# A change to a kernel

A Trainium2 kernel in Tile. Each change is traced through the code before it is run; then its result is given, and at the end why.

## The inputs

From the reference program:

~~~python
kernel_name = 'mk_adj_preln_d2_adj_512_d5d6c1'
def setup_inputs(seed: int = 0):
    np.random.seed(seed)
    _w = jnp.asarray
    def _rec_inputs():
        import jax
        import jax.numpy as jnp
        _gk = jax.random.key(seed)
        x = -0.0002928 + 1 * jax.random.normal(jax.random.fold_in(_gk, 1), (64, 256, 512), jnp.float32)
        _w = (1.0 + jnp.arange(256, dtype=jnp.float32)) ** -0.5
        _w = _w / _w.mean()
        _pij = jnp.clip(0.0625 * _w[:, None] * _w[None, :], 0.0, 1.0)
        _a = jax.random.uniform(jax.random.fold_in(_gk, 2), (256, 256)) < _pij
        _af = _a.astype(jnp.float32)
        adj = _af
        return x, adj
    x, adj = _rec_inputs()
    def _L0_gnn_setup():
        import jax, jax.numpy as jnp
        import numpy as np
        B, N, D, H = (4, 2048, 512, 8)
        HD = D // H
        key = jax.random.key(seed)
        ks = jax.random.split(key, 10)
        x = jax.random.normal(ks[0], (B, N, D), dtype=jnp.float32)
        adj = (jax.random.uniform(ks[1], (N, N)) < 0.1).astype(jnp.float32)
        s = 1.0 / np.sqrt(D)
        Wq = jax.random.normal(ks[2], (D, D), dtype=jnp.float32) * s
        Wk = jax.random.normal(ks[3], (D, D), dtype=jnp.float32) * s
        Wv = jax.random.normal(ks[4], (D, D), dtype=jnp.float32) * s
        Wo = jax.random.normal(ks[5], (D, D), dtype=jnp.float32) * s
        bq = jnp.zeros((D,), jnp.float32)
        bk = jnp.zeros((D,), jnp.float32)
        bv = jnp.zeros((D,), jnp.float32)
        bo = jnp.zeros((D,), jnp.float32)
        return {'x': x, 'adj': adj, 'Wq': Wq, 'bq': bq, 'Wk': Wk, 'bk': bk, 'Wv': Wv, 'bv': bv, 'Wo': Wo, 'bo': bo}
    _L0_gnn_all = _L0_gnn_setup()
    _L0_gnn_in = {k: v for k, v in _L0_gnn_all.items() if k in ('Wq', 'bq', 'Wk', 'bk', 'Wv', 'bv', 'Wo', 'bo', )}
    del _L0_gnn_all
    def _L1_gnn_setup():
        import jax, jax.numpy as jnp
        import numpy as np
        ALPHA = 0.2
        key = jax.random.key(seed)
        k0, k1, k2, k3 = jax.random.split(key, 4)
        B, N, C, F = (64, 1024, 512, 512)
        x = jax.random.normal(k0, (B, N, C), dtype=jnp.float32)
        W = jax.random.normal(k1, (C, F), dtype=jnp.float32) * (1.414 / np.sqrt(C + F))
        a = jax.random.normal(k2, (2 * F, 1), dtype=jnp.float32) * (1.414 / np.sqrt(2 * F + 1))
        beta = jnp.ones((1,), dtype=jnp.float32)
        mask = (jax.random.uniform(k3, (N, N)) < 0.3).astype(jnp.float32)
        return {'x': x, 'W': W, 'a': a, 'beta': beta, 'mask': mask}
    _L1_gnn_all = _L1_gnn_setup()
    _L1_gnn_in = {k: v for k, v in _L1_gnn_all.items() if k in ('W', 'a', 'beta', )}
    del _L1_gnn_all
    return {
        "x": x,
        "adj": adj,
        "L0_gnn_Wq": _L0_gnn_in["Wq"],
        "L0_gnn_bq": _L0_gnn_in["bq"],
        "L0_gnn_Wk": _L0_gnn_in["Wk"],
        "L0_gnn_bk": _L0_gnn_in["bk"],
        "L0_gnn_Wv": _L0_gnn_in["Wv"],
        "L0_gnn_bv": _L0_gnn_in["bv"],
        "L0_gnn_Wo": _L0_gnn_in["Wo"],
        "L0_gnn_bo": _L0_gnn_in["bo"],
        "L1_gnn_W": _L1_gnn_in["W"],
        "L1_gnn_a": _L1_gnn_in["a"],
        "L1_gnn_beta": _L1_gnn_in["beta"],
    }
~~~

## The kernel

This version passes the check below. Parts that the changes do not touch are left out, as marked.

~~~python
from contextlib import ExitStack
import concourse.bass as bass
import concourse.tile as tile
from concourse import mybir
from concourse.masks import make_identity
from concourse._compat import with_exitstack
F32 = mybir.dt.float32
I32 = mybir.dt.int32
AF = mybir.ActivationFunctionType
ALU = mybir.AluOpType
AX = mybir.AxisListType
ENG = mybir.EngineType
PSUM = bass.MemoryType.PSUM
P = 128
EPS = 1e-5
ALPHA = 0.2
SAFE = 1.0e30
@with_exitstack
def kernel_body(ctx: ExitStack, tc: tile.TileContext, x, adj, wq, bq, wk, bk, wv, bv, wo, bo, w, a, beta, out):
    nc = tc.nc
    B, N, D = x.shape
    H = 8
    HD = D // H
    HH = HD // 2
    NT = N // P
    DC = D // P
    QSCALE = 1.0 / 8.0
    NP = B // 2
    assert HD == 64 and N == 256 and D == 512 and B % 2 == 0
    const = ctx.enter_context(tc.tile_pool(name="const", bufs=1))
    pools = {}
    def sb(shape, tag, name, bufs=2):
        return pools["sb"].tile(shape, F32, tag=tag, name=name, bufs=bufs)
    BUFS = {"set": 13, "qk": 8, "v": 4, "pt": 4, "y": 4, "xr": 4, "e": 2, "eT": 2, "m": 2, "c": 3, "u": 4}
    def blk(tag, name):
        return sb([P, 2, N], tag, name, BUFS[tag])
    def bank(name):
        return pools["ps"].tile([P, 512], F32, tag="ps", name=name, bufs=8)
    def two(ps):
        return ps.rearrange("p (j n) -> p j n", j=2)
    main = ExitStack()
    pools["sb"] = main.enter_context(tc.tile_pool(name="sb", bufs=1))
    pools["ps"] = main.enter_context(tc.tile_pool(name="ps", bufs=1, space=PSUM))
    XT, A, QK, V, PT, PP, OT, XR, Y, H2, SC, ATT, ET = ({} for _ in range(13))
    def load(p):
        for g in (2 * p, 2 * p + 1):
            for t in range(NT):
                XT[g, t] = sb([P, D], "xt", f"x_{g}_{t}", 4)
                nc.sync.dma_start(XT[g, t], x[g, t * P:(t + 1) * P, :])
    load(0)
    ident = const.tile([P, P], F32, name="ident")
    make_identity(nc, ident)
    ones = const.tile([P, P], F32, name="ones")
    nc.gpsimd.memset(ones, 1.0)
    mhalf = const.tile([P, 2 * NT], F32, name="mhalf")
    nc.gpsimd.memset(mhalf, -0.5)
    acc = const.tile([P, N], F32, name="acc")
    nc.gpsimd.memset(acc, 0.0)
    gsums = const.tile([P, B * NT], F32, name="gsums")
# ... lines 60 to 63 left out
    def weight(name, src, permuted=False):
        raw = const.tile([P, 3, 2, N], F32, name=f"{name}_b")
        b12 = blk("set", f"{name}_b12")
        tt = const.tile([P, 4, 2, N], F32, name=f"{name}_t")
        for dst, r, f in ((raw[:, 0], 0, 0), (raw[:, 1], 1, 0), (b12, 0, 1), (raw[:, 2], 1, 1)):
            if permuted:
                for i in range(4):
                    nc.sync.dma_start(dst[i * HH:(i + 1) * HH], wo_rows(src)[r, i, :, :, f * N:(f + 1) * N])
            else:
                nc.sync.dma_start(dst, rows_in_order(src)[r, :, :, f * N:(f + 1) * N])
        b11, b21, b22 = (raw[:, i] for i in range(3))
        t1, t2, t3, t4 = (tt[:, i] for i in range(4))
        nc.vector.tensor_tensor(t1, b12, b11, ALU.subtract)
        nc.vector.tensor_tensor(t2, b22, t1, ALU.subtract)
        nc.vector.tensor_tensor(t3, b12, b22, ALU.subtract)
        nc.vector.tensor_tensor(t4, b21, t2, ALU.subtract)
        return {1: b11, 2: b21, 3: b22, 4: t4, 5: t1, 6: t2, 7: t3}, b12
    def column(name, src):
        t = const.tile([P, DC], F32, name=name)
# ... lines 83 to 85 left out
    WQ, _ = weight("wq", wq)
    WK, _ = weight("wk", wk)
    bq_sb = column("bq", bq)
    bk_sb = column("bk", bk)
    adj_sb = const.tile([P, NT, N], F32, name="adj_sb")
    nc.sync.dma_start(adj_sb, adj.rearrange("(t p) k -> p t k", p=P))
    WV, _ = weight("wv", wv)
    betai = const.tile([P, 3 * P], F32, name="betai")
    war = const.tile([P, 2, D], F32, name="war")
    maskT = const.tile([P, NT, N], F32, name="maskT")
    bo2 = const.tile([P, D], F32, name="bo2")
    def masks():
        m = blk("e", "mask")
        nc.vector.tensor_scalar(m, adj_sb, -1.0, 1.0, ALU.mult, ALU.add)
        nc.scalar.activation(m, m, AF.Exp, scale=-1.0e9)
        ps = bank("maskt")
        for k in range(NT):
            for t in range(NT):
                nc.tensor.transpose(ps[:, k * N + t * P:k * N + (t + 1) * P], m[:, t, k * P:(k + 1) * P], ident)
        nc.vector.tensor_copy(maskT, ps)
    def along(ps, cols):
        for c, col in enumerate(cols):
            nc.tensor.transpose(ps[:, c * P:(c + 1) * P], col.to_broadcast([P, P]), ident)
    def project_b():
        WO, b12 = weight("wo", wo, True)
        nc.sync.dma_start(bo2, bo.partition_broadcast(P))
        bvc = sb([P, DC], "bvc", "bvc", 1)
        with nc.allow_non_contiguous_dma(reason="a bias, once"):
            bv_v = bv.rearrange("(q i s d) -> i d q s", q=2, i=4, s=2, d=HH)
            for i in range(4):
                for q in range(2):
                    nc.sync.dma_start(bvc[i * HH:(i + 1) * HH, 2 * q:2 * q + 2], bv_v[i, :, q, :])
        ps = bank("pbo")
        for c in range(DC):
            cb = sb([P, P], "rec", f"bvb_{c}")
            nc.vector.tensor_scalar(cb, ones, bvc[:, c:c + 1], None, ALU.mult)
            for f in range(2):
                b = ((WO[1], b12), (WO[2], WO[3]))[c // 2][f]
                nc.tensor.matmul(ps[:, f * N:(f + 1) * N], cb, b[:, c % 2, :], start=(c == 0 and f == 0),
                                 stop=(c == DC - 1), skip_group_check=True)
        nc.vector.scalar_tensor_tensor(bo2, bo2, -1.0, ps, op0=ALU.add, op1=ALU.add)
        return WO
    def project_a():
        WW, b12 = weight("w", w)
        bt = sb([P, 1], "bt", "beta", 1)
        nc.sync.dma_start(bt, beta.partition_broadcast(P))
        nc.gpsimd.memset(betai, 0.0)
        nc.vector.tensor_scalar(betai[:, P:2 * P], ident, bt, None, ALU.mult)
        wa = sb([P, 2, DC, 2], "wa", "wa", 1)
        for j in range(2):
            aj = sb([P, D], "xr", f"a_{j}", BUFS["xr"])
            nc.sync.dma_start(aj, a[j * D:(j + 1) * D, 0].partition_broadcast(P))
            for c in range(DC):
                for f in range(2):
                    b = ((WW[1], b12), (WW[2], WW[3]))[c // 2][f]
                    prod = sb([P, N], "rec", f"prod_{j}_{c}_{f}")
                    nc.vector.scalar_tensor_tensor(prod, b[:, c % 2, :], 1.0, aj[:, f * N:(f + 1) * N], op0=ALU.mult,
                                                   op1=ALU.mult, accum_out=wa[:, j, c, f:f + 1])
        nc.vector.tensor_tensor(wa[:, :, :, 0], wa[:, :, :, 0], wa[:, :, :, 1], ALU.add)
        for j in range(2):
            ps = bank(f"pwa_{j}")
            along(ps, [wa[:, j, c, 0:1] for c in range(DC)])
            nc.vector.tensor_copy(war[:, j, :], ps)
        return WW
    MV = {}
    def stats(key, n, i, f, src):
        if key not in MV:
            MV[key] = (sb([P, n, 2, 6], f"st{n}", f"st_{key}"), sb([P, n, 2], f"mv{n}", f"mv_{key}"))
        nc.vector.bn_stats(MV[key][0][:, i, f, :], src)
    def scales(key, pieces):
        st, mv = MV.pop(key)
        n = mv.shape[1]
        for i in range(n):
            nc.vector.bn_aggr(mv[:, i, :], st[:, i, :pieces, :])
        rstd = sb([P, n], f"rstd{n}", f"rstd_{key}")
        mr = sb([P, n], f"mr{n}", f"mr_{key}")
        nc.gpsimd.tensor_scalar(rstd, mv[:, :, 1], EPS, 1.0, ALU.add, ALU.mult)
        nc.gpsimd.tensor_tensor(rstd, rstd, mhalf[:, :n], ALU.pow)
        nc.gpsimd.tensor_tensor(mr, mv[:, :, 0], rstd, ALU.mult)
        return rstd, mr
    def minus(mr, key):
        n = mr.shape[1]
        nmr = sb([P, n], f"nmr{n}", f"nmr_{key}")
        nc.scalar.mul(nmr, mr, -1.0)
        return nmr
    class Unit:
        def __init__(self, name, mm):
            self.name, self.mm = name, mm
        def p(self, i):
            if i in (2, 3):
                self.mm(i, self.a if i == 2 else self.b, False)
                return
            ps = bank(f"{self.name}_p{i}")
            setattr(self, {1: "a", 4: "d", 5: "b", 6: "k", 7: "k"}[i], ps)
            self.mm(i, ps, True)
            if i == 1:
                self.u2 = blk("u", f"{self.name}_u2")
                nc.scalar.copy(self.u2, two(ps))
            if i == 6:
                nc.vector.tensor_tensor(self.u2, two(ps), self.u2, ALU.add)
            if i == 7:
                self.u3 = blk("u", f"{self.name}_u3")
                nc.vector.tensor_tensor(self.u3, two(ps), self.u2, ALU.add)
    class Nothing:
        def __getattr__(self, name):
            return lambda *args: None
    def blocks(key, name):
        s = A[key] = {"name": name}
        return s
    def combine_31(s, a21, a22):
# ... lines 196 to 198 left out
        a22(s[5], ALU.add, s["a21"])
    def combine_2(s):
        s[6] = blk("set", f"s2_{s['name']}")
        nc.vector.tensor_tensor(s[6], s[5], s[1], ALU.subtract)
    def combine_4(s):
        s[3] = blk("set", f"s4_{s['name']}")
        nc.vector.tensor_tensor(s[3], s[2], s[6], ALU.subtract)
    BLOCK = (1, 2, "a21", 4)
    def x_stats(p, i):
        stats(f"x{p}", 2 * NT, i, 0, XT[2 * p + i // NT, i % NT])
    def x_normal(p, sc, i):
        xt = XT[2 * p + i // NT, i % NT]
        nc.scalar.activation(xt, xt, AF.Identity, bias=sc[1][:, i:i + 1], scale=sc[0][:, i:i + 1])
    def x_t(p):
        s = blocks(("h", p), f"h{p}")
        pss = {}
        for gi in range(2):
            g = 2 * p + gi
            for half in range(2):
                ps = pss[gi, half] = bank(f"tr_{g}_{half}")
                for c in range(2):
                    for t in range(NT):
                        f0 = (2 * half + c) * P
                        nc.tensor.transpose(ps[:, c * N + t * P:c * N + (t + 1) * P], XT[g, t][:, f0:f0 + P], ident)
                dst = blk("set", f"h_{g}_{half}")
                nc.scalar.activation(dst, two(ps), AF.Relu)
                s[BLOCK[2 * gi + half]] = dst
        def relu_of(ps):
            return lambda dst, op, other: nc.vector.scalar_tensor_tensor(dst, two(ps), 0.0, other, op0=ALU.max, op1=op)
        combine_31(s, relu_of(pss[1, 0]), relu_of(pss[1, 1]))
        for g in (2 * p, 2 * p + 1):
            for t in range(NT):
                XT.pop((g, t))
# ... lines 232 to 241 left out
        def new(self, gi, fh):
            d = 2 * fh + self.ft
            dst = QK[2 * self.pair + gi, d] = blk("qk", f"qk_{2 * self.pair + gi}_{d}")
            return dst, (bq_sb[:, d:d + 1], bk_sb[:, d:d + 1])
        def put11(self):
            dst, bias = self.new(0, 0)
            for j in range(2):
                nc.scalar.activation(dst[:, j, :], self.a[:, j * N:(j + 1) * N], AF.Identity, bias=bias[j])
# ... lines 250 to 254 left out
        def put2(self):
            self.put(1, 1, self.b, self.u3)
            self.put(1, 0, self.d, self.u3)
        def put12(self):
            self.put(0, 1, self.b, self.u2)
# ... lines 260 to 270 left out
        def new(self, gi, fh):
            dst = V[2 * self.pair + gi, fh] = blk("v", f"v_{2 * self.pair + gi}_{fh}")
            return dst
        def put11(self):
            nc.scalar.copy(self.new(0, 0), two(self.a))
        def put2(self):
            nc.vector.tensor_tensor(self.new(1, 1), two(self.b), self.u3, ALU.add)
            nc.vector.tensor_tensor(self.new(1, 0), two(self.d), self.u3, ALU.add)
        def put12(self):
            nc.vector.tensor_tensor(self.new(0, 1), two(self.b), self.u2, ALU.add)
    def scores(b, q, between=None):
        pss = [bank(f"sc_{b}_{q}_{i}") for i in range(4)]
        for pair in range(2):
            qk = QK.pop((b, 2 * q + pair))
            for k in range(NT):
                for h in range(2):
                    hs = slice(h * HD, (h + 1) * HD)
                    nc.tensor.matmul(pss[2 * pair + h][:, k * N:(k + 1) * N], qk[hs, 1, k * P:(k + 1) * P],
                                     qk[hs, 0, :], start=True, stop=True)
        for i in range(4):
            pt = PT[b, q, i] = blk("pt", f"pt_{b}_{q}_{i}")
            nc.scalar.activation(pt, two(pss[i]), AF.Exp, scale=QSCALE)
            nc.gpsimd.tensor_tensor(pt, pt, maskT, ALU.mult)
            pp = PP[b, q, i] = sb([P, N], "pp", f"pp_{b}_{q}_{i}", 4)
            nc.gpsimd.tensor_tensor(pp, pt[:, 0, :], pt[:, 1, :], ALU.add)
            if between and i in between:
                between[i]()
    def weigh(v, pts, name):
        ps = bank(f"av_{name}")
# ... lines 300 to 306 left out
    def values(b, q):
        ps = weigh(V.pop((b, q)), [PT.pop((b, q, i)) for i in range(4)], f"{b}_{q}")
        sums = bank(f"sm_{b}_{q}")
        for i in range(4):
            nc.tensor.matmul(sums[i * HH:(i + 1) * HH, :N], ones[:, :HH], PP.pop((b, q, i)), start=True, stop=True)
        rec = sb([P, N], "rec", f"rec_{b}_{q}")
        nc.vector.reciprocal(rec, sums[:, :N])
        nc.vector.tensor_tensor(acc, sums[:, :N], acc, ALU.add)
        OT[b, q] = blk("set", f"oT_{b}_{q}")
        nc.vector.tensor_tensor(OT[b, q], two(ps), rec.unsqueeze(1).to_broadcast([P, 2, N]), ALU.mult)
        return lambda: nc.gpsimd.tensor_tensor(acc, acc, rec, ALU.add)
    def o_blocks(p):
        s = blocks(("o", p), f"o{p}")
        for i, (gi, q) in zip(BLOCK, ((0, 0), (0, 1), (1, 0), (1, 1))):
            s[i] = OT.pop((2 * p + gi, q))
        def of(src):
            return lambda dst, op, other: nc.gpsimd.tensor_tensor(dst, src, other, op)
        combine_31(s, of(s["a21"]), of(s[4]))
    def residual(p, gi, fh):
        g = 2 * p + gi
        r = XR[g, fh] = blk("xr", f"xr_{g}_{fh}")
        nc.sync.dma_start(r, x[g].rearrange("(t p) c -> p t c", p=P)[:, :, fh * N:(fh + 1) * N])
        nc.gpsimd.tensor_tensor(r, r, bo2[:, fh * N:(fh + 1) * N].unsqueeze(1).to_broadcast([P, 2, N]), ALU.add)
    class UnitO(Unit):
# ... lines 331 to 333 left out
        def new(self, gi, fh):
            g = 2 * self.pair + gi
            y = Y[g, fh] = blk("y", f"y_{g}_{fh}")
            return y, XR.pop((g, fh))
        def put11(self):
            y, r = self.new(0, 0)
            nc.vector.tensor_tensor(y, two(self.a), r, ALU.add)
        def put(self, gi, fh, ps, u):
            y, r = self.new(gi, fh)
            nc.vector.tensor_tensor(y, two(ps), u, ALU.add)
            nc.vector.tensor_tensor(y, y, r, ALU.add)
        def put_in(self, gi, fh, ps, u):
            y, r = self.new(gi, fh)
            nc.vector.tensor_tensor(two(ps), two(ps), u, ALU.add)
            nc.vector.tensor_tensor(y, two(ps), r, ALU.add)
        def put2(self):
            self.put(1, 1, self.b, self.u3)
            self.put_in(1, 0, self.d, self.u3)
        def put12(self):
            self.put_in(0, 1, self.b, self.u2)
    def y_stats(g, fh):
        for t in range(NT):
            stats(f"y{g}", NT, t, fh, Y[g, fh][:, t, :])
    def normal(g, rstd, mr):
        nmr = minus(mr, f"y{g}")
        h2 = H2[g] = sb([P, NT, D], "h2", f"h2_{g}")
        SC[g] = sb([P, NT, 2], "s12", f"s12_{g}", 3)
        for t in range(NT):
            for f in range(2):
                nc.scalar.activation(h2[:, t, f * N:(f + 1) * N], Y[g, f][:, t, :], AF.Relu, bias=nmr[:, t:t + 1],
                                     scale=rstd[:, t:t + 1])
    def node_sums(g, t):
        for j in range(2):
            pr = sb([P, D], "c", f"pr_{g}_{t}_{j}", BUFS["c"])
            nc.vector.scalar_tensor_tensor(pr, H2[g][:, t, :], 1.0, war[:, j, :], op0=ALU.mult, op1=ALU.mult,
                                           accum_out=SC[g][:, t, j:j + 1])
    def gat_scores(g):
        sc = SC.pop(g)
        ps = bank(f"pe_{g}")
        along(ps, [sc[:, t, 1:2] for t in range(NT)])
        e = ATT[g] = blk("e", f"e_{g}")
        for t in range(NT):
            nc.vector.scalar_tensor_tensor(e[:, t, :], ps[:, :N], sc[:, t, 0:1], adj_sb[:, t, :], op0=ALU.add,
                                           op1=ALU.mult)
        nc.vector.scalar_tensor_tensor(e, e, ALPHA, e, op0=ALU.mult, op1=ALU.max)
    def gat_exp(g):
        for t in range(NT):
            i = NT * g + t
            nc.scalar.activation(ATT[g][:, t, :], ATT[g][:, t, :], AF.Exp, accum_out=gsums[:, i:i + 1])
    def gat_divide(e, sums, name):
        rec = sb([P, NT], "grec", f"grec_{name}", 3)
        nc.vector.reciprocal(rec, sums)
        for t in range(NT):
            nc.vector.scalar_tensor_tensor(e[:, t, :], e[:, t, :], rec[:, t:t + 1],
                                           betai[:, (1 - t) * P:(3 - t) * P], op0=ALU.mult, op1=ALU.add)
    def gat_t(g):
        e = ATT.pop(g)
        ET[g] = blk("eT", f"eT_{g}")
        ps = bank(f"at_{g}")
        for k in range(NT):
            for t in range(NT):
                nc.tensor.transpose(ps[:, k * N + t * P:k * N + (t + 1) * P], e[:, t, k * P:(k + 1) * P], ident)
        nc.scalar.copy(ET[g], two(ps))
    def gat_z(p):
        s = blocks(("z", p), f"z{p}")
        pss = {}
        for gi in range(2):
            g = 2 * p + gi
            h2, eT = H2.pop(g), ET.pop(g)
            for half in range(2):
                ps = pss[gi, half] = bank(f"pz_{g}_{half}")
                for f in range(2):
                    fs = slice((2 * half + f) * P, (2 * half + f + 1) * P)
                    for k in range(NT):
                        nc.tensor.matmul(ps[:, f * N:(f + 1) * N], h2[:, k, fs], eT[:, k, :],
                                         start=(k == 0), stop=(k == NT - 1))
                dst = blk("set", f"z_{g}_{half}")
                nc.scalar.copy(dst, two(ps))
                s[BLOCK[2 * gi + half]] = dst
        def of(ps):
            return lambda dst, op, other: nc.vector.tensor_tensor(dst, two(ps), other, op)
        combine_31(s, of(pss[1, 0]), of(pss[1, 1]))
    class UnitW(Unit):
        def __init__(self, p):
            self.pair, self.o = p, {}
            super().__init__(f"w_{p}", nodes_mm(A.pop(("z", p)), WW))
        def elu(self, gi, fh, src, o=None):
            g = 2 * self.pair + gi
            m = blk("m", f"m_{g}_{fh}")
            nc.scalar.activation(m, src, AF.Relu, scale=-1.0)
            nc.scalar.activation(m, m, AF.Exp, scale=-1.0)
            o = o or blk("c", f"o_{g}_{fh}")
            nc.vector.scalar_tensor_tensor(o, src, 0.0, Y.pop((g, fh)), op0=ALU.max, op1=ALU.add)
            self.o[gi, fh] = (o, m)
        def finish(self, gi, fh, eng):
            g = 2 * self.pair + gi
            o, m = self.o[gi, fh]
            eng.tensor_tensor(o, o, m, ALU.add)
            nc.sync.dma_start(out[g].rearrange("(t p) c -> p t c", p=P)[:, :, fh * N:(fh + 1) * N], o)
        def put11(self):
            self.elu(0, 0, two(self.a))
        def put2(self):
            c = blk("c", f"o_{2 * self.pair + 1}_1")
            nc.vector.tensor_tensor(c, two(self.b), self.u3, ALU.add)
            nc.vector.tensor_tensor(two(self.d), two(self.d), self.u3, ALU.add)
            self.elu(1, 1, c, c)
            self.elu(1, 0, two(self.d))
        def put12(self):
            nc.vector.tensor_tensor(two(self.b), two(self.b), self.u2, ALU.add)
            self.elu(0, 1, two(self.b))
    def whole(u):
        for i in (1, 4, 6, 2):
            u.p(i)
        u.put11()
        u.p(7)
        u.p(5)
        u.put2()
    with tc.manual_schedule(engines={ENG.PE}):
        for i in range(2 * NT):
            x_stats(0, i)
        sc = scales("x0", 1)
        sc = sc[0], minus(sc[1], "x0")
        for i in range(2 * NT):
            x_normal(0, sc, i)
        x_t(0)
        s = A["h", 0]
        combine_2(s)
        combine_4(s)
        load(1)
        ua, ub, uv = UnitQK(0, 0), UnitQK(0, 1), UnitV(0)
        whole(ua)
        ub.p(1)
        ua.p(3)
        ua.put12()
        for i in (4, 6, 2):
            ub.p(i)
        ub.put11()
        ub.p(7)
        ub.p(5)
        ub.put2()
        masks()
        ub.p(3)
        ub.put12()
        scores(0, 0)
        whole(uv)
        WO = project_b()
        uv.p(3)
        uv.put12()
        A.pop(("h", 0))
        WW = None
        with tc.manual_schedule(engines={ENG.DVE, ENG.Activation, ENG.Pool}):
            nothing = Nothing()
            for p in range(NP + 2):
                now, nxt, prev, last = p < NP, p + 1 < NP, 0 <= p - 1 < NP, 0 <= p - 2 < NP
                g0, g1 = 2 * p, 2 * p + 1
                b0, b1 = g0 - 2, g1 - 2
                add = None
                if now and p > 0:
                    scores(g0, 0)
                uw = UnitW(p - 2) if last else nothing
                uw.p(1)
                if nxt:
                    x_stats(p + 1, 0)
                    x_stats(p + 1, 1)
                uw.p(4)
                if nxt:
                    x_stats(p + 1, 2)
                    x_stats(p + 1, 3)
                uw.p(6)
                uw.p(2)
                uw.put11()
                uw.p(7)
                uw.p(5)
                uw.put2()
                uw.finish(0, 0, nc.gpsimd)
                if nxt:
                    xsc = scales(f"x{p + 1}", 1)
                if prev:
                    o_blocks(p - 1)
                if now:
                    add = values(g0, 0)
                    scores(g0, 1, {1: add})
                if p == 0:
                    WW = project_a()
                uw.p(3)
                if prev:
                    combine_2(A["o", p - 1])
                if nxt:
                    xsc = xsc[0], minus(xsc[1], f"x{p + 1}")
                    x_normal(p + 1, xsc, 0)
                    x_normal(p + 1, xsc, 1)
                uo = UnitO(p - 1) if prev else nothing
                uo.p(1)
                uw.finish(1, 1, nc.vector)
                uw.put12()
                uw.finish(1, 0, nc.vector)
                if nxt:
                    x_normal(p + 1, xsc, 2)
                    x_normal(p + 1, xsc, 3)
                uo.p(4)
                if prev:
                    combine_4(A["o", p - 1])
                uo.p(6)
                uw.finish(0, 1, nc.vector)
                uo.p(2)
                uo.put11()
                if nxt:
                    x_t(p + 1)
                if p + 2 < NP:
                    load(p + 2)
                uo.p(7)
                if nxt:
                    combine_2(A["h", p + 1])
                if prev:
                    y_stats(b0, 0)
                uo.p(5)
                uo.put2()
                A.pop(("o", p - 1), None)
                if now:
                    add = values(g0, 1)
                def scales_1():
                    add()
                    if prev:
                        S1[0] = scales(f"y{b1}", 2)
                def scales_0():
                    if prev:
                        S1[1] = scales(f"y{b0}", 2)
                S1 = {}
                if prev:
                    y_stats(b1, 1)
                    y_stats(b1, 0)
                if nxt:
                    combine_4(A["h", p + 1])
                uo.p(3)
                uo.put12()
                if prev:
                    y_stats(b0, 1)
                if now:
                    scores(g1, 0, {1: scales_1, 3: scales_0})
                elif prev:
                    S1[0] = scales(f"y{b1}", 2)
                    S1[1] = scales(f"y{b0}", 2)
                ua, ub, uv = (UnitQK(p + 1, 0), UnitQK(p + 1, 1), UnitV(p + 1)) if nxt else (nothing,) * 3
                ua.p(1)
                ua.p(4)
                if prev:
                    normal(b1, *S1[0])
                ua.p(6)
                if prev:
                    node_sums(b1, 0)
                    node_sums(b1, 1)
                ua.p(2)
                ua.put11()
                if prev:
                    normal(b0, *S1[1])
                ua.p(7)
                if prev:
                    node_sums(b0, 0)
                ua.p(5)
                ua.put2()
                if now:
                    add = values(g1, 0)
                    scores(g1, 1, {1: add})
                if prev:
                    node_sums(b0, 1)
                ua.p(3)
                ua.put12()
                ub.p(1)
                if prev:
                    gat_scores(b1)
                    gat_scores(b0)
                ub.p(4)
                if prev:
                    gat_exp(b1)
                    gat_exp(b0)
                ub.p(6)
                ub.p(2)
                ub.put11()
                ub.p(7)
                if prev:
                    for g in (b1, b0):
                        gat_divide(ATT[g], gsums[:, NT * g:NT * (g + 1)], g)
                ub.p(5)
                ub.put2()
                if now:
                    values(g1, 1)()
                uv.p(1)
                if prev:
                    gat_t(b1)
                    gat_t(b0)
                ub.p(3)
                ub.put12()
                uv.p(4)
                uv.p(6)
                uv.p(2)
                uv.put11()
                if now:
                    for gi, fh in ((0, 0), (1, 1), (1, 0), (0, 1)):
                        residual(p, gi, fh)
                uv.p(7)
                uv.p(5)
                uv.put2()
                if prev:
                    gat_z(p - 1)
                uv.p(3)
                uv.put12()
                if prev:
                    combine_2(A["z", p - 1])
                    combine_4(A["z", p - 1])
                A.pop(("h", p + 1), None)
    def shifted_scores(g):
        gat_scores(g)
        e = ATT[g]
        nmax = sb([P, NT], "gmax", f"gmax_{g}", 3)
        ssum = sb([P, NT], "gsum", f"gsum_{g}", 3)
        nc.vector.tensor_reduce(nmax, e, AX.X, ALU.max, negate=True)
        for t in range(NT):
            nc.scalar.activation(e[:, t, :], e[:, t, :], AF.Exp, bias=nmax[:, t:t + 1],
                                 accum_out=ssum[:, t:t + 1])
        gat_divide(e, ssum, g)
# ... lines 654 to 656 left out
        ok = sb([P, N], "rec", f"ok_{j}")
# ... lines 658 to 660 left out
    ps = bank("count")
    nc.tensor.matmul(ps[:1, :3], ones[:, :1], bad, start=True, stop=True)
    count = const.tile([1, 1], F32, name="count_f")
    nc.vector.tensor_reduce(count, ps[:1, :3], AX.X, ALU.add)
    flag = const.tile([1, 1], I32, name="flag")
    nc.vector.tensor_copy(flag, count)
    main.close()
    def general(src, dst, W, mask):
# ... lines 669 to 673 left out
        rstd, mr = scales("fx", 1)
        nmr = minus(mr, "fx")
# ... lines 676 to 683 left out
        qk = []
# ... lines 685 to 735 left out
        for f in range(2):
            y_stats("f", f)
        normal("f", *scales("yf", 2))
# ... lines 739 to 763 left out
    with tc.If(again > 0):
        with ExitStack() as st:
            pools["sb"] = st.enter_context(tc.tile_pool(name="fsb", bufs=1))
            pools["ps"] = st.enter_context(tc.tile_pool(name="fps", bufs=1, space=PSUM))
            W = []
# ... lines 769 to 783 left out
_INS = ['x', 'adj', 'L0_gnn_Wq', 'L0_gnn_bq', 'L0_gnn_Wk', 'L0_gnn_bk', 'L0_gnn_Wv', 'L0_gnn_bv',
        'L0_gnn_Wo', 'L0_gnn_bo', 'L1_gnn_W', 'L1_gnn_a', 'L1_gnn_beta']
_OUTS = [((64, 256, 512), 'float32')]
def kernel(**inputs):
# ... lines 788 to 793 left out
    arrays, args = {}, []
    for name in _INS:
        a = _np.ascontiguousarray(inputs[name])
        arrays[f"in_{name}_dram"] = a
        args.append(nc.dram_tensor(f"in_{name}_dram", a.shape, _mybir.dt.from_np(a.dtype), kind="ExternalInput").ap())
    for i, (shape, dtype) in enumerate(_OUTS):
        dt = _mybir.dt.from_np(_np.dtype(dtype))
        args.append(nc.dram_tensor(f"out_{i}_dram", shape, dt, kind="ExternalOutput").ap())
# ... lines 802 to 807 left out
~~~

## The check

Each version is built for the chip and then run in the instruction-level simulator with its race detector on. The run must end, and the outputs must be finite and agree with the reference within bounds. A version can fail by a data race, a semaphore race, a deadlock, NaN or inf, wrong values, a read of memory that it has not written, or a refusal by the build. The simulator fills memory that was never written with NaN and refuses most reads of bytes that still belong to an earlier tile. Tile gives a tile its slot at its first write; tiles of one tag take their slots in the order in which the code first writes them, while other ready work may be reordered; a deadlock over slots is found when the kernel is built.

## Change 1, to the kernel above

~~~diff
--- before.py
+++ after.py
@@ -26,7 +26,7 @@
     DC = D // P
     QSCALE = 1.0 / 8.0
     NP = B // 2
-    assert HD == 64 and N == 256 and D == 512 and B % 2 == 0
+    assert HD == 64 and N == 256 and D == 512 and B % 2 == 0 and NP > 4
     const = ctx.enter_context(tc.tile_pool(name="const", bufs=1))
     pools = {}
     def sb(shape, tag, name, bufs=2):
@@ -126,27 +126,34 @@
         nc.vector.scalar_tensor_tensor(bo2, bo2, -1.0, ps, op0=ALU.add, op1=ALU.add)
         return WO
     def project_a():
-        WW, b12 = weight("w", w)
+        blocks_w, b12 = weight("w", w)
+        WW.update(blocks_w)
         bt = sb([P, 1], "bt", "beta", 1)
         nc.sync.dma_start(bt, beta.partition_broadcast(P))
-        nc.gpsimd.memset(betai, 0.0)
-        nc.vector.tensor_scalar(betai[:, P:2 * P], ident, bt, None, ALU.mult)
         wa = sb([P, 2, DC, 2], "wa", "wa", 1)
+        aj = []
         for j in range(2):
-            aj = sb([P, D], "xr", f"a_{j}", BUFS["xr"])
-            nc.sync.dma_start(aj, a[j * D:(j + 1) * D, 0].partition_broadcast(P))
-            for c in range(DC):
-                for f in range(2):
-                    b = ((WW[1], b12), (WW[2], WW[3]))[c // 2][f]
-                    prod = sb([P, N], "rec", f"prod_{j}_{c}_{f}")
-                    nc.vector.scalar_tensor_tensor(prod, b[:, c % 2, :], 1.0, aj[:, f * N:(f + 1) * N], op0=ALU.mult,
-                                                   op1=ALU.mult, accum_out=wa[:, j, c, f:f + 1])
-        nc.vector.tensor_tensor(wa[:, :, :, 0], wa[:, :, :, 0], wa[:, :, :, 1], ALU.add)
-        for j in range(2):
-            ps = bank(f"pwa_{j}")
-            along(ps, [wa[:, j, c, 0:1] for c in range(DC)])
-            nc.vector.tensor_copy(war[:, j, :], ps)
-        return WW
+            aj.append(sb([P, D], "xr", f"a_{j}", BUFS["xr"]))
+            nc.sync.dma_start(aj[j], a[j * D:(j + 1) * D, 0].partition_broadcast(P))
+        def part(n):
+            if n < 4:
+                j = n // 2
+                for c in (2 * (n % 2), 2 * (n % 2) + 1):
+                    for f in range(2):
+                        b = ((WW[1], b12), (WW[2], WW[3]))[c // 2][f]
+                        prod = sb([P, N], "rec", f"prod_{j}_{c}_{f}")
+                        nc.vector.scalar_tensor_tensor(prod, b[:, c % 2, :], 1.0, aj[j][:, f * N:(f + 1) * N],
+                                                       op0=ALU.mult, op1=ALU.mult, accum_out=wa[:, j, c, f:f + 1])
+            elif n == 4:
+                nc.vector.tensor_tensor(wa[:, :, :, 0], wa[:, :, :, 0], wa[:, :, :, 1], ALU.add)
+                nc.gpsimd.memset(betai, 0.0)
+                nc.vector.tensor_scalar(betai[:, P:2 * P], ident, bt, None, ALU.mult)
+            else:
+                for j in range(2):
+                    ps = bank(f"pwa_{j}")
+                    along(ps, [wa[:, j, c, 0:1] for c in range(DC)])
+                    nc.vector.tensor_copy(war[:, j, :], ps)
+        return part
     MV = {}
     def stats(key, n, i, f, src):
         if key not in MV:
@@ -186,9 +193,6 @@
             if i == 7:
                 self.u3 = blk("u", f"{self.name}_u3")
                 nc.vector.tensor_tensor(self.u3, two(ps), self.u2, ALU.add)
-    class Nothing:
-        def __getattr__(self, name):
-            return lambda *args: None
     def blocks(key, name):
         s = A[key] = {"name": name}
         return s
@@ -351,11 +355,10 @@
             self.put_in(1, 0, self.d, self.u3)
         def put12(self):
             self.put_in(0, 1, self.b, self.u2)
-    def y_stats(g, fh):
-        for t in range(NT):
-            stats(f"y{g}", NT, t, fh, Y[g, fh][:, t, :])
-    def normal(g, rstd, mr):
-        nmr = minus(mr, f"y{g}")
+    def y_stats(key, n, i, g, fh):
+        for t in range(NT):
+            stats(f"y{key}", n, i + t, fh, Y[g, fh][:, t, :])
+    def normal(g, rstd, nmr):
         h2 = H2[g] = sb([P, NT, D], "h2", f"h2_{g}")
         SC[g] = sb([P, NT, 2], "s12", f"s12_{g}", 3)
         for t in range(NT):
@@ -441,206 +444,364 @@
         def put12(self):
             nc.vector.tensor_tensor(two(self.b), two(self.b), self.u2, ALU.add)
             self.elu(0, 1, two(self.b))
-    def whole(u):
-        for i in (1, 4, 6, 2):
+    def products(u, *which):
+        for i in which:
             u.p(i)
-        u.put11()
-        u.p(7)
-        u.p(5)
-        u.put2()
-    with tc.manual_schedule(engines={ENG.PE}):
+            if i == 2:
+                u.put11()
+            if i == 5:
+                u.put2()
+            if i == 3:
+                u.put12()
+    SCALE = {}
+    def x_scales(p):
+        SCALE["x", p] = scales(f"x{p}", 1)
+    def x_normals(p, *which):
+        if 0 in which:
+            rstd, mr = SCALE["x", p]
+            SCALE["x", p] = rstd, minus(mr, f"x{p}")
+        for i in which:
+            x_normal(p, SCALE["x", p], i)
+    def y_stats_0(p):
+        y_stats(p, 2 * NT, 0, 2 * p, 0)
+    def y_stats_1(p):
+        y_stats(p, 2 * NT, NT, 2 * p + 1, 1)
+        y_stats(p, 2 * NT, NT, 2 * p + 1, 0)
+    def y_stats_2(p):
+        y_stats(p, 2 * NT, 0, 2 * p, 1)
+    def y_scales(p):
+        SCALE["y", p] = scales(f"y{p}", 2)
+    def y_normal(p, gi):
+        if gi == 1:
+            rstd, mr = SCALE["y", p]
+            SCALE["y", p] = rstd, minus(mr, f"y{p}")
+        normal(2 * p + gi, *(c[:, NT * gi:NT * (gi + 1)] for c in SCALE["y", p]))
+    def y_sums(p, gi, *which):
+        for t in which:
+            node_sums(2 * p + gi, t)
+    def divide(p):
+        for g in (2 * p + 1, 2 * p):
+            gat_divide(ATT[g], gsums[:, NT * g:NT * (g + 1)], g)
+    def residuals(p):
+        for gi, fh in ((0, 0), (1, 1), (1, 0), (0, 1)):
+            residual(p, gi, fh)
+    def combine_24(s):
+        combine_2(s)
+        combine_4(s)
+    def start():
         for i in range(2 * NT):
             x_stats(0, i)
-        sc = scales("x0", 1)
-        sc = sc[0], minus(sc[1], "x0")
-        for i in range(2 * NT):
-            x_normal(0, sc, i)
+        x_scales(0)
+        x_normals(0, *range(2 * NT))
         x_t(0)
-        s = A["h", 0]
-        combine_2(s)
-        combine_4(s)
+        combine_24(A["h", 0])
         load(1)
         ua, ub, uv = UnitQK(0, 0), UnitQK(0, 1), UnitV(0)
-        whole(ua)
+        products(ua, 1, 4, 6, 2, 7, 5)
         ub.p(1)
-        ua.p(3)
-        ua.put12()
-        for i in (4, 6, 2):
-            ub.p(i)
-        ub.put11()
-        ub.p(7)
-        ub.p(5)
-        ub.put2()
+        products(ua, 3)
+        products(ub, 4, 6, 2, 7, 5)
         masks()
-        ub.p(3)
-        ub.put12()
+        products(ub, 3)
         scores(0, 0)
-        whole(uv)
-        WO = project_b()
-        uv.p(3)
-        uv.put12()
-        A.pop(("h", 0))
-        WW = None
+        products(uv, 1, 4, 6, 2, 7, 5)
+        wo_blocks = project_b()
+        products(uv, 3)
+        return wo_blocks
+    def first():
+        for i in range(2 * NT):
+            x_stats(1, i)
+        x_scales(1)
+        add = values(0, 0)
+        scores(0, 1, {1: add})
+        x_normals(1, *range(2 * NT))
+        x_t(1)
+        load(2)
+        s = A["h", 1]
+        ua, ub, uv = UnitQK(1, 0), UnitQK(1, 1), UnitV(1)
+        ua.p(1)
+        combine_24(s)
+        products(ua, 4, 6)
+        prods = project_a()
+        prods(0)
+        products(ua, 2, 7)
+        add = values(0, 1)
+        prods(1)
+        scores(1, 0, {1: add})
+        products(ua, 5)
+        ub.p(1)
+        prods(2)
+        products(ub, 4)
+        products(ua, 3)
+        products(ub, 6, 2)
+        prods(3)
+        add = values(1, 0)
+        scores(1, 1, {1: add})
+        products(ub, 7, 5)
+        uv.p(1)
+        products(ub, 3)
+        prods(4)
+        products(uv, 4)
+        for i in range(2 * NT):
+            x_stats(2, i)
+        values(1, 1)()
+        o_blocks(0)
+        x_scales(2)
+        products(uv, 6)
+        combine_2(A["o", 0])
+        products(uv, 2)
+        x_normals(2, *range(2 * NT))
+        products(uv, 7)
+        combine_4(A["o", 0])
+        products(uv, 5)
+        residuals(0)
+        prods(5)
+        return uv
+    def second(uv):
+        p = 1
+        scores(2, 0)
+        products(uv, 3)
+        uo = UnitO(0)
+        products(uo, 1, 4, 6, 2)
+        x_t(2)
+        load(3)
+        products(uo, 7)
+        combine_2(A["h", 2])
+        y_stats_0(0)
+        products(uo, 5)
+        add = values(2, 0)
+        y_stats_1(0)
+        combine_4(A["h", 2])
+        ua, ub, uv = UnitQK(2, 0), UnitQK(2, 1), UnitV(2)
+        products(uo, 3)
+        y_stats_2(0)
+        scores(2, 1, {1: lambda: (add(), y_scales(0))})
+        ua.p(1)
+        products(ua, 4)
+        y_normal(0, 1)
+        products(ua, 6, 2)
+        y_normal(0, 0)
+        products(ua, 7)
+        y_sums(0, 1, 0, 1)
+        add = values(2, 1)
+        scores(3, 0, {1: add})
+        products(ua, 5)
+        ub.p(1)
+        y_sums(0, 0, 0)
+        products(ub, 4)
+        products(ua, 3)
+        products(ub, 6, 2)
+        y_sums(0, 0, 1)
+        add = values(3, 0)
+        scores(3, 1, {1: add})
+        gat_scores(1)
+        gat_scores(0)
+        products(ub, 7)
+        gat_exp(1)
+        gat_exp(0)
+        products(ub, 5)
+        uv.p(1)
+        products(ub, 3)
+        divide(0)
+        products(uv, 4)
+        gat_t(1)
+        gat_t(0)
+        values(3, 1)()
+        products(uv, 6, 2)
+        residuals(1)
+        products(uv, 7, 5)
+        gat_z(0)
+        products(uv, 3)
+        combine_24(A["z", 0])
+    def round(p, v):
+        g0, g1 = 2 * p, 2 * p + 1
+        scores(g0, 0)
+        uw = UnitW(p - 2)
+        uw.p(1)
+        x_stats(p + 1, 0)
+        x_stats(p + 1, 1)
+        uw.p(4)
+        x_stats(p + 1, 2)
+        x_stats(p + 1, 3)
+        products(uw, 6, 2, 7, 5)
+        uw.finish(0, 0, nc.gpsimd)
+        x_scales(p + 1)
+        o_blocks(p - 1)
+        add = values(g0, 0)
+        scores(g0, 1, {1: add})
+        uw.p(3)
+        combine_2(A["o", p - 1])
+        x_normals(p + 1, 0, 1)
+        uo = UnitO(p - 1)
+        uo.p(1)
+        uw.finish(1, 1, nc.vector)
+        uw.put12()
+        uw.finish(1, 0, nc.vector)
+        x_normals(p + 1, 2, 3)
+        uo.p(4)
+        combine_4(A["o", p - 1])
+        uo.p(6)
+        uw.finish(0, 1, nc.vector)
+        products(uo, 2)
+        x_t(p + 1)
+        if p + 2 < NP:
+            load(p + 2)
+        uo.p(7)
+        combine_2(A["h", p + 1])
+        y_stats_0(p - 1)
+        products(uo, 5)
+        add = values(g0, 1)
+        y_stats_1(p - 1)
+        combine_4(A["h", p + 1])
+        products(uo, 3)
+        y_stats_2(p - 1)
+        scores(g1, 0, {1: lambda: (add(), y_scales(p - 1))})
+        ua, ub = UnitQK(p + 1, 0), UnitQK(p + 1, 1)
+        products(ua, 1, 4)
+        y_normal(p - 1, 1)
+        products(ua, 6)
+        y_sums(p - 1, 1, 0, 1)
+        products(ua, 2)
+        y_normal(p - 1, 0)
+        products(ua, 7, 5)
+        y_sums(p - 1, 0, 0)
+        add = values(g1, 0)
+        scores(g1, 1, {1: add})
+        products(ua, 3)
+        y_sums(p - 1, 0, 1)
+        products(ub, 1)
+        gat_scores(g1 - 2)
+        products(ub, 4)
+        gat_exp(g1 - 2)
+        gat_scores(g0 - 2)
+        products(ub, 6)
+        gat_exp(g0 - 2)
+        products(ub, 2, 7)
+        divide(p - 1)
+        products(ub, 5)
+        if not v:
+            gat_t(g1 - 2)
+            gat_t(g0 - 2)
+        values(g1, 1)()
+        uv = UnitV(p + 1)
+        if v:
+            uv.p(1)
+            gat_t(g1 - 2)
+            gat_t(g0 - 2)
+        products(ub, 3)
+        if v:
+            products(uv, 4, 6, 2)
+        residuals(p)
+        if v:
+            products(uv, 7, 5)
+        gat_z(p - 1)
+        if v:
+            products(uv, 3)
+        combine_24(A["z", p - 1])
+        return uv
+    def last(uv):
+        p = NP - 1
+        g0, g1 = 2 * p, 2 * p + 1
+        scores(g0, 0)
+        products(uv, 1, 4, 6, 2, 7)
+        o_blocks(p - 1)
+        products(uv, 5)
+        add = values(g0, 0)
+        combine_24(A["o", p - 1])
+        scores(g0, 1, {1: add})
+        products(uv, 3)
+        uo = UnitO(p - 1)
+        products(uo, 1, 4, 6, 2, 7)
+        add = values(g0, 1)
+        y_stats_0(p - 1)
+        scores(g1, 0, {1: add})
+        products(uo, 5)
+        y_stats_1(p - 1)
+        uw = UnitW(p - 2)
+        products(uw, 1, 4)
+        products(uo, 3)
+        y_stats_2(p - 1)
+        products(uw, 6)
+        add = values(g1, 0)
+        y_scales(p - 1)
+        scores(g1, 1, {1: add})
+        y_normal(p - 1, 1)
+        products(uw, 2)
+        y_sums(p - 1, 1, 0, 1)
+        y_normal(p - 1, 0)
+        products(uw, 7, 5)
+        uw.finish(0, 0, nc.gpsimd)
+        y_sums(p - 1, 0, 0, 1)
+        gat_scores(g1 - 2)
+        gat_scores(g0 - 2)
+        uw.finish(1, 1, nc.vector)
+        gat_exp(g1 - 2)
+        gat_exp(g0 - 2)
+        uw.finish(1, 0, nc.vector)
+        values(g1, 1)()
+        divide(p - 1)
+        products(uw, 3)
+        o_blocks(p)
+        gat_t(g1 - 2)
+        gat_t(g0 - 2)
+        uw.finish(0, 1, nc.vector)
+        residuals(p)
+        combine_2(A["o", p])
+        gat_z(p - 1)
+        combine_4(A["o", p])
+    def end():
+        p = NP - 1
+        g0, g1 = 2 * p, 2 * p + 1
+        uo = UnitO(p)
+        products(uo, 1, 4)
+        combine_24(A["z", p - 1])
+        products(uo, 6, 2, 7)
+        y_stats_0(p)
+        products(uo, 5)
+        y_stats_1(p)
+        uw = UnitW(p - 1)
+        products(uw, 1, 4)
+        products(uo, 3)
+        y_stats_2(p)
+        y_scales(p)
+        y_normal(p, 1)
+        y_normal(p, 0)
+        products(uw, 6, 2)
+        y_sums(p, 1, 0, 1)
+        y_sums(p, 0, 0, 1)
+        products(uw, 7)
+        gat_scores(g1)
+        gat_exp(g1)
+        products(uw, 5)
+        uw.finish(0, 0, nc.gpsimd)
+        gat_scores(g0)
+        gat_exp(g0)
+        divide(p)
+        uw.finish(1, 1, nc.gpsimd)
+        uw.finish(1, 0, nc.gpsimd)
+        gat_t(g1)
+        products(uw, 3)
+        gat_t(g0)
+        gat_z(p)
+        uw.finish(0, 1, nc.gpsimd)
+        combine_24(A["z", p])
+        uw = UnitW(p)
+        products(uw, 1, 4, 6, 2, 7, 5)
+        uw.finish(0, 0, nc.gpsimd)
+        products(uw, 3)
+        uw.finish(1, 1, nc.vector)
+        uw.finish(1, 0, nc.gpsimd)
+        uw.finish(0, 1, nc.vector)
+    with tc.manual_schedule(engines={ENG.PE}):
+        WO = start()
+        WW = {}
         with tc.manual_schedule(engines={ENG.DVE, ENG.Activation, ENG.Pool}):
-            nothing = Nothing()
-            for p in range(NP + 2):
-                now, nxt, prev, last = p < NP, p + 1 < NP, 0 <= p - 1 < NP, 0 <= p - 2 < NP
-                g0, g1 = 2 * p, 2 * p + 1
-                b0, b1 = g0 - 2, g1 - 2
-                add = None
-                if now and p > 0:
-                    scores(g0, 0)
-                uw = UnitW(p - 2) if last else nothing
-                uw.p(1)
-                if nxt:
-                    x_stats(p + 1, 0)
-                    x_stats(p + 1, 1)
-                uw.p(4)
-                if nxt:
-                    x_stats(p + 1, 2)
-                    x_stats(p + 1, 3)
-                uw.p(6)
-                uw.p(2)
-                uw.put11()
-                uw.p(7)
-                uw.p(5)
-                uw.put2()
-                uw.finish(0, 0, nc.gpsimd)
-                if nxt:
-                    xsc = scales(f"x{p + 1}", 1)
-                if prev:
-                    o_blocks(p - 1)
-                if now:
-                    add = values(g0, 0)
-                    scores(g0, 1, {1: add})
-                if p == 0:
-                    WW = project_a()
-                uw.p(3)
-                if prev:
-                    combine_2(A["o", p - 1])
-                if nxt:
-                    xsc = xsc[0], minus(xsc[1], f"x{p + 1}")
-                    x_normal(p + 1, xsc, 0)
-                    x_normal(p + 1, xsc, 1)
-                uo = UnitO(p - 1) if prev else nothing
-                uo.p(1)
-                uw.finish(1, 1, nc.vector)
-                uw.put12()
-                uw.finish(1, 0, nc.vector)
-                if nxt:
-                    x_normal(p + 1, xsc, 2)
-                    x_normal(p + 1, xsc, 3)
-                uo.p(4)
-                if prev:
-                    combine_4(A["o", p - 1])
-                uo.p(6)
-                uw.finish(0, 1, nc.vector)
-                uo.p(2)
-                uo.put11()
-                if nxt:
-                    x_t(p + 1)
-                if p + 2 < NP:
-                    load(p + 2)
-                uo.p(7)
-                if nxt:
-                    combine_2(A["h", p + 1])
-                if prev:
-                    y_stats(b0, 0)
-                uo.p(5)
-                uo.put2()
-                A.pop(("o", p - 1), None)
-                if now:
-                    add = values(g0, 1)
-                def scales_1():
-                    add()
-                    if prev:
-                        S1[0] = scales(f"y{b1}", 2)
-                def scales_0():
-                    if prev:
-                        S1[1] = scales(f"y{b0}", 2)
-                S1 = {}
-                if prev:
-                    y_stats(b1, 1)
-                    y_stats(b1, 0)
-                if nxt:
-                    combine_4(A["h", p + 1])
-                uo.p(3)
-                uo.put12()
-                if prev:
-                    y_stats(b0, 1)
-                if now:
-                    scores(g1, 0, {1: scales_1, 3: scales_0})
-                elif prev:
-                    S1[0] = scales(f"y{b1}", 2)
-                    S1[1] = scales(f"y{b0}", 2)
-                ua, ub, uv = (UnitQK(p + 1, 0), UnitQK(p + 1, 1), UnitV(p + 1)) if nxt else (nothing,) * 3
-                ua.p(1)
-                ua.p(4)
-                if prev:
-                    normal(b1, *S1[0])
-                ua.p(6)
-                if prev:
-                    node_sums(b1, 0)
-                    node_sums(b1, 1)
-                ua.p(2)
-                ua.put11()
-                if prev:
-                    normal(b0, *S1[1])
-                ua.p(7)
-                if prev:
-                    node_sums(b0, 0)
-                ua.p(5)
-                ua.put2()
-                if now:
-                    add = values(g1, 0)
-                    scores(g1, 1, {1: add})
-                if prev:
-                    node_sums(b0, 1)
-                ua.p(3)
-                ua.put12()
-                ub.p(1)
-                if prev:
-                    gat_scores(b1)
-                    gat_scores(b0)
-                ub.p(4)
-                if prev:
-                    gat_exp(b1)
-                    gat_exp(b0)
-                ub.p(6)
-                ub.p(2)
-                ub.put11()
-                ub.p(7)
-                if prev:
-                    for g in (b1, b0):
-                        gat_divide(ATT[g], gsums[:, NT * g:NT * (g + 1)], g)
-                ub.p(5)
-                ub.put2()
-                if now:
-                    values(g1, 1)()
-                uv.p(1)
-                if prev:
-                    gat_t(b1)
-                    gat_t(b0)
-                ub.p(3)
-                ub.put12()
-                uv.p(4)
-                uv.p(6)
-                uv.p(2)
-                uv.put11()
-                if now:
-                    for gi, fh in ((0, 0), (1, 1), (1, 0), (0, 1)):
-                        residual(p, gi, fh)
-                uv.p(7)
-                uv.p(5)
-                uv.put2()
-                if prev:
-                    gat_z(p - 1)
-                uv.p(3)
-                uv.put12()
-                if prev:
-                    combine_2(A["z", p - 1])
-                    combine_4(A["z", p - 1])
-                A.pop(("h", p + 1), None)
+            uv = first()
+            second(uv)
+            for p in range(2, NP - 1):
+                uv = round(p, p < NP - 2)
+            last(uv)
+            end()
     def shifted_scores(g):
         gat_scores(g)
         e = ATT[g]
@@ -734,8 +895,9 @@
                                      start=(c == 0), stop=(c == DC - 1))
                 nc.vector.tensor_tensor(Y["f", f][:, t, :], ps[:, :N], xt[:, t, f * N:(f + 1) * N], ALU.add)
         for f in range(2):
-            y_stats("f", f)
-        normal("f", *scales("yf", 2))
+            y_stats("f", NT, 0, "f", f)
+        rstd, mr = scales("yf", 2)
+        normal("f", rstd, minus(mr, "fy"))
         for t in range(NT):
             node_sums("f", t)
         shifted_scores("f")
~~~

### Trace

1. The diff, hunk by hunk.
- The assert gains `NP > 4`; B = 64 gives NP = 32. The `BUFS` line is not in the diff.
- `project_a` becomes a loader that returns `part(n)`. It touches tags "set" (w_b12), "xr" (a_0, a_1), "rec", "wa" and "bt", the tiles `betai` and `war`, and two "ps" banks.
- `Nothing` is removed.
- `y_stats(key, n, i, g, fh)` and `normal(g, rstd, nmr)` change signature; y statistics move from tags st2/mv2 to st4/mv4.
- The single loop over `NP + 2` and the straight-line code before it become `start`, `first`, `second`, `round`, `last` and `end`. It touches many tags, among them ps 8, set 13, qk 8, v 4, pt 4, y 4, xr 4, u 4, c 3, m 2, e 2.
- `general` calls the new `y_stats` and `normal`.

2. `project_a` split. `aj` has two tiles of tag "xr", read through `prods(3)`; `residuals(0)` first writes "xr" after that, so at most 4 are live. `b12` is read in n = 0 and n = 2 only. `wa` is written in parts 0 to 3, summed in part 4 and transposed in part 5. `war` and `betai` are first used by `y_sums` and `divide` in `second`, after parts 4 and 5. `memset(betai)` on GpSimd targets SBUF, which is legal.

3. Tag "rec" (2 slots). In `first`, `add = values(0, 1)` keeps one rec alive while `prods(1)` writes four products that nothing reads. Can the products starve? One slot remains and each product is released by its own write. Should a product have to wait for the held slot, `add` is on Pool inside `scores(1, 0, ...)`, whose QK tiles came from `start`; nothing there waits for the products. Closed.

4. y statistics. For pair p, `y_stats_0` fills rows 0 and 1 with f = 0, `y_stats_1` rows 2 and 3 with f = 1 and 0, `y_stats_2` rows 0 and 1 with f = 1. All eight records are written before `y_scales(p)`. `mhalf[:, :n]` with n = 4 fits its `2 * NT` columns. `y_normal(p, 1)` makes nmr, then gi = 1 takes columns 2:4 and gi = 0 takes 0:2. In `round` the x scales are finished (`x_normals(p + 1, 2, 3)`) before `y_scales(p - 1)`, so two slots suffice.

5. XT, QK and V. `load(2)` follows `x_t(1)`, `load(3)` follows `x_t(2)`, and the round loads p + 2 after `x_t(p + 1)`: 4 live. QK in `first`: 6, then 4 after `scores(0, 1)`, 5 after ua's `put11`, 3 after `scores(1, 0)`, and rising to 8 at ub's `put12`. Within 8. V: `values(1, 1)` precedes uv's `put11`; in `last`, uv writes all four after the preceding round has used the older four. Within 4.

6. Tag "set" (13), middle rounds. After `second`: z0 has 7 and OT has 4, making 11. In `round(2)` uw takes it to 5, `o_blocks(1)` to 6, and `x_t(3)` peaks at 10; `values(g1, 1)` leaves 11. With v true, uv brings it to 5 before `gat_z`, which peaks at 11. Fits, taking `combine_31` to create blocks 7 and 5 (its lines are partly left out).

7. "set" at p = NP - 2 = 30, where v is False. h31 holds 7 and OT 4, so `gat_z(29)` gets slots 12 and 13 and its third copy finds none. Does that close a cycle? The third copy is on ScalarE; PE can continue past it. Banks then: two pz banks still held, four for `scores(62, 0)`, then a and d for `uv.p(1)` and `uv.p(4)`, eight in all. Those products release h1 and h4, so the third and fourth copies proceed. The exps then free the score banks, `uv.p(6)` and `uv.p(2)` release two more blocks for `combine_31`, and `uv.p(7)` releases one for `combine_24`. Slow, yet no cycle in the printed lines.

8. Tag "y" (4 slots): `"y": 4` in `BUFS`. Writers are UnitO's `new`, `y = Y[g, fh] = blk("y", ...)`, four tiles per pair. The final reader is UnitW's `elu`, through `Y.pop((g, fh))` in `nc.vector.scalar_tensor_tensor(o, src, 0.0, Y.pop((g, fh)), ...)`.
- First trip: `second` writes Y of pair 0 through `uo = UnitO(0)`. Four live.
- `round(2)`: `uw = UnitW(0)` runs `put11`, `put2` and `put12` before `uo = UnitO(1)` reaches `products(uo, 2)`. All four old tiles have had their last read. Four live.
- `round(30)`: `UnitW(28)` consumes Y of pair 28, then `UnitO(29)` writes Y of pair 29. Four live at the end of the round.
- `last`, p = 31: `uo = UnitO(p - 1)` is UnitO(30), with `products(uo, 1, 4, 6, 2, 7)`. `uw = UnitW(p - 2)` is UnitW(29), created only after `products(uo, 5)`.

9. Does anything release a Y of pair 29 before UnitO(30) writes? At i == 2, `put11` runs `nc.vector.tensor_tensor(y, two(self.a), r, ALU.add)` into `y_60_0`, the fifth tile of the tag. The four held are (58, 0), (59, 1), (59, 0) and (58, 1). Their statistics and `y_normal(29, ...)` ended in `round(30)`, but `elu` has not read them. The earliest such read is in `products(uw, 2)`, after `products(uo, 1, 4, 6, 2, 7)`, `products(uo, 5)` and `products(uo, 3)`.

10. Could the release overtake, as in step 7? There the blocked engine differed from the releasing one. Here the blocked write is on `nc.vector` and the releasing read is on `nc.vector`, later in the code. Both stand inside `manual_schedule(engines={ENG.DVE, ENG.Activation, ENG.Pool})`, which keeps the written order; the Trainium skill also gives VectorE a strict FIFO queue. So `y_60_0` waits for a slot that only a later VectorE instruction can give up. No other engine makes the final read. This is a cycle on every schedule, independent of left-out lines.

11. Remaining places. `end` repeats the pattern: `UnitO(31)` writes Y before `UnitW(30)` reads its own. For xr, `residuals(31)` follows UnitO(30)'s puts and fits. In `general`, `y_stats("f", NT, 0, "f", f)` uses key "yf" and `scales("yf", 2)` finds it; `minus(mr, "fy")` supplies nmr.

12. Weighing. Steps 2 to 7 show no fault; the tight "set" passage resolves because PE runs ahead. Step 10 is a certain slot cycle on tag "y" in `last`, met while slots are assigned, before any value could go wrong. The forecast is that the build reports a deadlock.

Verdict before the run: it deadlocks (chance of passing: 4 in 100).

### Result

The version deadlocked.

~~~text
DeadlockException: Deadlock detected!
Tile xr_62_0_22732 (needed by I-22733, InstDMACopy from kernel.py::332) is waiting for a slot of tag 'xr' of pool 'sb' (bufs=4); all of that tag's slots are held by xr_60_0_22179, xr_60_1_22188, xr_61_0_22185, xr_61_1_22182.
Tile y_60_0_22395 (needed by I-22396, InstTensorTensor from kernel.py::344) is waiting for a slot of tag 'y' of pool 'sb' (bufs=4); all of that tag's slots are held by y_58_0_21779, y_58_1_21874, y_59_0_21834, y_59_1_21831.
If the tiles on a line above must be live at the same time, raise bufs= for their tag or give some of them another tag.
  line 964, in kernel: with _tile.TileContext(nc) as tc:
~~~

## Trying a fix

Steps 8 to 10 found this: y_60_0 waits while y_58_0, y_58_1, y_59_0 and y_59_1 await UnitW(29). The xr line follows, since UnitO(30) frees xr_60 and xr_61. Pair NP - 2 needs other slots; "xt" idles after x_t(NP - 1). That also cures step 11's repeat in end.

~~~diff
--- before.py
+++ after.py
@@ -32,5 +32,5 @@
     def sb(shape, tag, name, bufs=2):
         return pools["sb"].tile(shape, F32, tag=tag, name=name, bufs=bufs)
-    BUFS = {"set": 13, "qk": 8, "v": 4, "pt": 4, "y": 4, "xr": 4, "e": 2, "eT": 2, "m": 2, "c": 3, "u": 4}
+    BUFS = {"set": 13, "qk": 8, "v": 4, "pt": 4, "y": 4, "xr": 4, "e": 2, "eT": 2, "m": 2, "c": 3, "u": 4, "xt": 4}
     def blk(tag, name):
         return sb([P, 2, N], tag, name, BUFS[tag])
@@ -338,5 +338,5 @@
         def new(self, gi, fh):
             g = 2 * self.pair + gi
-            y = Y[g, fh] = blk("y", f"y_{g}_{fh}")
+            y = Y[g, fh] = blk("xt" if self.pair == NP - 2 else "y", f"y_{g}_{fh}")
             return y, XR.pop((g, fh))
         def put11(self):
~~~

Pair 30 takes the four "xt" slots, free once x_t(31) has transposed its input. Pair 31 takes the "y" slots that UnitW(29) frees in last. Both shapes are 2 KiB per partition, so no space is added. The risk is a hidden cycle: "set" reaches 13 in last while z29 stays whole, but PE can run on to uv.p(3) and uo.p(4) and free h3 and o4. A pass is likely, short of certain because of left-out lines. Chance of passing: 83 in 100.

The patched version passed the check.

The run confirms that the build finds no slot cycle and that values agree; the patched version was not run on a chip. The patch cures the fault: pair 30 waits for no "y" slot, and the order in `last` stands. It gives up no overlap that the code shows, only the idle "xt" slots in the tail. The count for `end` and the forecast's "set" passage rest on the whole run and partly on left-out lines; no run tested them alone. The 4 of "xt" now stands both in `load` and in `BUFS`, so both must change together.

## Why change 1 failed

The check's text says that a tile gets its slot at its first write. A tag whose slots are all held can go on only if the releasing read does not stand behind the waiting write on an engine kept in written order. That VectorE is one is read from `manual_schedule` listing `ENG.DVE`. Before the change, the loop ran `uw.put11`, `put2` and `put12` ahead of UnitO's writes, so four slots were enough.

On a chip. The build stops while the instructions are being ordered, so no program exists and nothing reaches a chip.

The trace in hindsight. Steps 9 and 10 decided it and hold. Recounting gives 11 "set" tiles after `second` and a peak of 11 in a middle round, four V tiles, and eight QK tiles at ub's `put12` in `first`. Step 6 leaned on the left-out `combine_31`; step 7 also leaned on `nodes_mm` for which block each product releases. The message lists no "set" tile, and the patched version passes with that passage unchanged. Step 11 named a second cycle in `end`, UnitO(31) before UnitW(30); no message showed it, and the patched version lacks it, since pair 30 then lives in "xt" while pair 31 takes the "y" slots that UnitW(29) has freed. Step 11's xr order is right.

To carry over. When a software pipeline is rewritten by hand with its own tail, recount each tag there. Where old and new tiles together need more slots than the tag has, check that no last read which must free a slot waits, directly or through other engines, behind the first write that needs it; otherwise change the order or give some tiles other slots.
